# A change to a kernel

A Trainium2 kernel in Tile for eight cores. Each change is traced through the code before it is run; then its result is given, and at the end why.

## The inputs

From the reference program:

~~~python
kernel_name = 'mk_seq_preln_d1_jaxref_r8_167e5a'
~~~

The reference program's inputs, by name, type and shape, before any split over the cores:

~~~text
L0_attn_x: bfloat16 [2, 1024, 128]
L0_attn_Wq: bfloat16 [128, 128]
L0_attn_bq: bfloat16 [128]
L0_attn_Wk: bfloat16 [128, 128]
L0_attn_bk: bfloat16 [128]
L0_attn_Wv: bfloat16 [128, 128]
L0_attn_bv: bfloat16 [128]
L0_attn_Wo: bfloat16 [128, 128]
L0_attn_bo: bfloat16 [128]
L0_attn_rel_emb: bfloat16 [32, 16]
L0_ffn_router_w: bfloat16 [8, 128]
L0_ffn_router_b: bfloat16 [8]
L0_ffn_w1: bfloat16 [8, 128, 512]
L0_ffn_b1: bfloat16 [8, 512]
L0_ffn_w2: bfloat16 [8, 512, 128]
L0_ffn_b2: bfloat16 [8, 128]
L0_ffn_gamma: bfloat16 [128]
L0_ffn_beta: bfloat16 [128]
~~~

## The kernel

This version passes the check below.

~~~python
import math
import numpy as np
import ml_dtypes
from concourse import mybir
import concourse.bass as bass
F32 = mybir.dt.float32
BF = mybir.dt.bfloat16
ACT = mybir.ActivationFunctionType
ALU = mybir.AluOpType
AX = mybir.AxisListType
P = 128
NH = 16
SCALE = 8 ** -0.5
HEADROOM = 10.0
TOP = 60.0
SLOPE = 1.5
EPS = 1e-5
def input_shard_spec():
    return {"L0_attn_x": ("core_a", None, None)}
def _bucket(n):
    n = np.maximum(n, 0)
    large = 16 + (
        np.log(np.maximum(n, 1).astype(np.float32) / np.float32(16)) / math.log(128 / 16) * 16
    ).astype(np.int32)
    return np.where(n < 16, n, np.minimum(large, 31))
def _bf_consts():
    ident = np.eye(P)
    rev = np.eye(P)[::-1]
    blk = np.zeros((P, P))
    for r in range(P):
        if r % 16 < 8:
            blk[r, 16 * (r // 16) + 8] = -SLOPE
    onehot = np.zeros((P, 384))
    for u in range(0, 256):
        onehot[_bucket(np.array(255 - u)), u] += 1.0
        onehot[31, u] -= 1.0
    return np.concatenate([ident, rev, blk, onehot], 1).astype(ml_dtypes.bfloat16)
def _sel_table():
    p = np.arange(P)
    t = np.zeros((8, P, 16), np.float32)
    for r in range(8):
        j = r % 4
        for v in (1, 2, 3):
            t[r, :, 2 * (v - 1)] = j >= v
            t[r, :, 2 * (v - 1) + 1] = j < v
        t[r, :, 6] = -1.0 if j == 0 else 0.0
    t[:, :, 8] = (p % 16 == 8) | (p % 16 == 9)
    t[:, :, 9] = p % 32 < 16
    t[:, :, 10] = p % 32 >= 16
    return t.reshape(8 * P, 16)
def kernel(tc, ins, outs):
    nc = tc.nc
    x = ins["L0_attn_x"]
    out = outs[0]
    bfc_d = nc.inline_tensor(_bf_consts(), name="bfc")
    sel_d = nc.inline_tensor(_sel_table(), name="selc")
    with tc.sbuf_pool(name="sb", bufs=1) as sb, tc.sbuf_pool(name="wk", bufs=4) as wk, \
            tc.psum_pool(name="ps", bufs=1) as ps, \
            tc.tile_pool(name="dr", bufs=1, space=bass.MemoryType.DRAM) as dr, tc.manual_schedule():
        def stile(dt=F32):
            return ps.tile([P, 1024 if dt == F32 else 2048], dt, name="S" if dt == F32 else "Sb", tag="S", bufs=3)
        def mtile(dt=F32):
            return ps.tile([P, 512 if dt == F32 else 1024], dt, name="m" if dt == F32 else "mb", tag="m")
        T = nc.tensor.transpose
        vec, act, pool = nc.vector, nc.scalar, nc.gpsimd
        def mm(o, l, r, start=False):
            nc.tensor.matmul(o, lhsT=l, rhs=r, start=start, stop=True, skip_group_check=True)
        xt = [sb.tile([P, 4, P], BF, name="xt%d" % h) for h in range(2)]
        xv = x[0].rearrange("(t p) d -> p t d", p=P)
        def xload(e, h, k):
            e.dma_start(out=xt[h][:, 2 * k:2 * k + 2, :], in_=xv[:, 4 * h + 2 * k:4 * h + 2 * k + 2, :])
        bfc = sb.tile([P, 384 + 384], BF, name="bfc_s")
        wqk = sb.tile([P, 4, P], BF, name="wqk")
        bq0 = sb.tile([1, P], BF, name="bq0")
        emb = sb.tile([32, NH], BF, name="emb")
        act.preload_act_table_set("natural_log_exp_and_others")
        xload(nc.sync, 1, 0)
        xload(act, 1, 1)
        xload(nc.sync, 0, 0)
        xload(act, 0, 1)
        nc.sync.dma_start(out=bfc[:, 0:384], in_=bfc_d[:, 0:384])
        act.dma_start(out=wqk[:, 0, :], in_=ins["L0_attn_Wk"][:, :])
        nc.sync.dma_start(out=wqk[:, 1, :], in_=ins["L0_attn_Wq"][:, :])
        act.dma_start(out=emb[:], in_=ins["L0_attn_rel_emb"][:, :])
        nc.sync.dma_start(out=bfc[:, 384:768], in_=bfc_d[:, 384:768])
        nc.sync.dma_start(out=bq0[:], in_=ins["L0_attn_bq"].rearrange("(o d) -> o d", o=1))
        PE, SP, POOL = mybir.EngineType.PE, mybir.EngineType.SP, mybir.EngineType.Pool
        wz = sb.tile([P, 2], BF, name="wz")
        vec.memset(wz[:], 0.0)
        pid = nc.partition_id(engines=[PE, SP, POOL])
        j = nc.snap(pid % 4, engines=[PE, SP, POOL])
        names = ["B4", "B3", "V2", "V3", "B1", "V1", "A0", "B0", "B2"]
        slot = {n: i for i, n in enumerate(names)}
        kbq = {"B4": 3 - j, "B3": 4 - j, "B2": 5 - j, "B1": 6 - j, "B0": 7 - j, "V2": 1 - ((j + 4) // 6),
               "V3": (j + 1) // 4, "V1": (j + 2) % 3, "A0": j}
        kof = {n: nc.snap(kbq[n] * P, engines=[PE]) for n in names}
        eps_ = ps.tile([P, 512], F32, name="eps_", tag="O")
        mm(eps_[0:2, 510:512], wz[:], wz[:], start=True)
        sel = sb.tile([P, 16], F32, name="sel")
        nc.sync.dma_start(out=sel[:], in_=sel_d[bass.ds(pid * P, P), :])
        nc.sync.dma_start(out=wqk[:, 2, :], in_=ins["L0_attn_Wv"][:, :])
        ident = bfc[:, 0:128]
        rev = bfc[:, 128:256]
        blk = bfc[:, 256:384]
        onehot = bfc[0:32, 384:768]
        epsb = sb.tile([P, 2], F32, name="epsb")
        vec.memset(epsb[:, 0:1], EPS)
        vec.memset(epsb[:, 1:2], 1e-20)
        wT = sb.tile([P, 2, 2, 8, 16], BF, name="wT")
        vec.memset(wT[:], 0.0)
        bqrow = sb.tile([1, NH, 16], BF, name="bqrow")
        vec.memset(bqrow[:], 0.0)
        vec.memset(bqrow[:, :, 8:9], HEADROOM)
        ones = sb.tile([P, 256], BF, name="ones")
        vec.memset(ones[:], 1.0)
        zmp = sb.tile([P, 2, 8, 16], BF, name="zmp")
        pool.memset(zmp[:], 0.0)
        V = sb.tile([P, 9, NH, 9], BF, name="V")
        pool.memset(V[:, :, :, 8:9], 1.0)
        er = sb.tile([NH, 384], BF, name="er")
        pool.memset(er[:, 256:384], 0.0)
        crow = sb.tile([P, 6, P], BF, name="crow")
        pool.memset(crow[:], 0.0)
        W = stile(BF)
        wsq = sb.tile([P, 2, P], BF, name="wsq")
        wTk = wT[:, 0].rearrange("p c h d -> p (c h d)")
        embp = sb.tile([32, NH], BF, name="embp")
        LB = sb.tile([P, 2, P], BF, name="LB")
        wn = sb.tile([P, 2], F32, name="wn")
        xna = sb.tile([P, 8, P], BF, name="xna")
        xnf = xna[:].rearrange("p t d -> p (t d)")
        st = [sb.tile([P, 4, 6], F32, name="st%d" % h) for h in range(2)]
        mv = [sb.tile([P, 4, 2], F32, name="mv%d" % h) for h in range(2)]
        lv = [sb.tile([P, 4], F32, name="lv%d" % h) for h in range(2)]
        rs = [sb.tile([P, 4], F32, name="rs%d" % h) for h in range(2)]
        nmr = [sb.tile([P, 4], F32, name="nmr%d" % h) for h in range(2)]
        def stats(h, ts):
            for t in ts:
                vec.bn_stats(out=st[h][:, t, :], in_=xt[h][:, t, :])
        def aggr(h):
            for t in range(4):
                vec.bn_aggr(out=mv[h][:, t, :], in_=st[h][:, t, :])
        def rstd(h):
            act.activation(lv[h][:], mv[h][:, :, 1], ACT.Ln, bias=epsb[:, 0:1])
            act.activation(rs[h][:], lv[h][:], ACT.Exp, scale=-0.5)
        def nm(h):
            vec.scalar_tensor_tensor(out=nmr[h][:], in0=mv[h][:, :, 0], scalar=-1.0, in1=rs[h][:], op0=ALU.mult,
                                     op1=ALU.mult)
        def apply_v(h, t):
            vec.tensor_scalar(out=xna[:, 4 * h + t, :], in0=xt[h][:, t, :], scalar1=mv[h][:, t, 0:1],
                              scalar2=rs[h][:, t:t + 1], op0=ALU.subtract, op1=ALU.mult)
        def apply_s(h, t):
            act.activation(xna[:, 4 * h + t, :], xt[h][:, t, :], ACT.Identity, scale=rs[h][:, t:t + 1],
                           bias=nmr[h][:, t:t + 1])
        Qps = mtile()
        Qv = Qps[:].rearrange("p (c x q) -> p c x q", c=2, x=2)
        xTq = [sb.tile([P, P], BF, name="xTq%d" % h) for h in range(2)]
        QM = sb.tile([P, 2, 2, 2, P], BF, name="QM")
        absq = sb.tile([P, 2, 2, P], BF, name="absq")
        def qproj(h):
            for c in range(2):
                mm(Qv[:, c, h], wT[:, 1, c].rearrange("p h d -> p (h d)"), xTq[h][:])
        def qshift(h):
            for c in range(2):
                mm(Qv[:, c, h], LB[:, c, :], absq[:, h, c])
        stats(1, range(4))
        aggr(1)
        stats(0, range(4))
        rstd(1)
        T(W[:, 0:P], wqk[:, 0, :], ident)
        act.activation(wT[:, 0, :, :, 0:8], W[:, 0:P].rearrange("p (c h d) -> p c h d", c=2, d=8), ACT.Copy)
        nm(1)
        aggr(0)
        pool.tensor_tensor(out=wsq[:].rearrange("p c m -> p (c m)"), in0=wTk, in1=wTk, op=ALU.mult)
        pool.tensor_copy(out=embp[:].rearrange("b (g c l) -> b g c l", g=4, c=2),
                         in_=emb[:].rearrange("b (c g l) -> b g c l", c=2, g=4))
        pool.tensor_copy(out=bqrow[:, :, 0:8], in_=bq0[:].rearrange("o (h d) -> o h d", d=8))
        apply_s(1, 0)
        apply_v(1, 1)
        apply_v(1, 2)
        apply_v(1, 3)
        rstd(0)
        T(W[:, P:2 * P], wqk[:, 1, :], ident)
        act.activation(wT[:, 1, :, :, 0:8], W[:, P:2 * P].rearrange("p (c h d) -> p c h d", c=2, d=8), ACT.Copy)
        nm(0)
        for c in range(2):
            mm(eps_[:, 384 + c:385 + c], wsq[:, c, :], ones[:, 0:1], start=True)
        act.activation(wn[:], eps_[:, 384:386], ACT.Ln, bias=epsb[:, 1:2])
        act.activation(wn[:], wn[:], ACT.Exp, scale=0.5)
        for c in range(2):
            pool.tensor_scalar(out=LB[:, c, :], in0=blk, scalar1=wn[:, c:c + 1], scalar2=None, op0=ALU.mult)
        for c in range(2):
            mm(Qv[:, c], bqrow[:].rearrange("o h d -> o (h d)")[:, c * P:(c + 1) * P], ones[0:1, 0:256], start=(c == 0))
        apply_v(0, 0)
        apply_v(0, 1)
        apply_v(0, 2)
        T(W[:, 3 * P:4 * P], xnf[:, bass.ds(kof["B0"], P)], rev)
        act.activation(xTq[1][:], W[:, 3 * P:4 * P], ACT.Copy)
        apply_s(0, 3)
        qproj(1)
        mm(eps_[0:NH, 0:384], embp[:], onehot, start=True)
        act.activation(absq[:, 1], Qv[:, :, 1], ACT.Abs)
        K = sb.tile([P, 2, 9 * P], BF, name="K")
        xT = sb.tile([P, 9 * P], BF, name="xT")
        wvT = sb.tile([P, P], BF, name="wvT")
        xps = stile(BF)
        def tslot(n):
            T(xps[:, slot[n] * P:(slot[n] + 1) * P], xnf[:, bass.ds(kof[n], P)], ident)
        def kproj(ps_, s0, s1):
            for c in range(2):
                mm(ps_[:, c], wT[:, 0, c].rearrange("p h d -> p (h d)"), xT[:, s0 * P:s1 * P], start=True)
        def qmask_v(h, l):
            vec.tensor_scalar(out=QM[:, h, l], in0=Qv[:, :, h], scalar1=sel[:, 9 + l:10 + l], scalar2=None, op0=ALU.mult)
        def kevac(dst0, dst1, src):
            vec.tensor_scalar(out=K[:, :, dst0 * P:dst1 * P], in0=src, scalar1=sel[:, 8:9], scalar2=None, op0=ALU.add)
        tslot("B4")
        T(xps[:, 9 * P:10 * P], xnf[:, bass.ds(kof["A0"], P)], rev)
        for n in names[1:5]:
            tslot(n)
        act.activation(xT[:, 0:P], xps[:, 0:P], ACT.Copy)
        vec.tensor_copy(out=xTq[0][:], in_=xps[:, 9 * P:10 * P])
        vec.tensor_copy(out=xT[:, P:5 * P], in_=xps[:, P:5 * P])
        qshift(1)
        k0 = stile()
        k0v = k0[:, 0:256].rearrange("p (c n) -> p c n", c=2)
        kproj(k0v, 0, 1)
        qproj(0)
        act.activation(er[:, 0:256], eps_[0:NH, 0:256], ACT.Exp, scale=SCALE)
        act.activation(K[:, :, 0:P], k0v, ACT.Identity, bias=sel[:, 8:9])
        act.activation(absq[:, 0], Qv[:, :, 0], ACT.Abs)
        qmask_v(1, 0)
        act.activation(QM[:, 1, 1], Qv[:, :, 1], ACT.Copy, scale=sel[:, 10:11])
        for n in names[5:9]:
            tslot(n)
        T(xps[:, 10 * P:11 * P], wqk[:, 2, :], ident)
        vec.tensor_copy(out=wvT[:], in_=xps[:, 10 * P:11 * P])
        vec.tensor_copy(out=xT[:, 5 * P:9 * P], in_=xps[:, 5 * P:9 * P])
        Ss, Ps = {}, {}
        def qslot(n, g, c):
            if n[0] == "B":
                return QM[32 * g:32 * g + 32, 1, :, c, :]
            if n[0] == "V":
                return QV[32 * g:32 * g + 32, int(n[1]) - 1, :, c, :]
            return QA[32 * g:32 * g + 32, :, c, :]
        def S_(i, split=False):
            n = names[i]
            Ss[i] = [stile(), stile()]
            order = [(c, g) for c in range(2) for g in range(4)]
            if split:
                order = [(c, g) for hp in range(2) for c in range(2) for g in (2 * hp, 2 * hp + 1)]
            for c, g in order:
                mm(Ss[i][g // 2][:, (g % 2) * 512 + c * 256:(g % 2) * 512 + (c + 1) * 256],
                   K[32 * g:32 * g + 32, c, i * P:(i + 1) * P], qslot(n, g, c), start=(c == 0))
        def exp_(i, hp):
            Pt = wk.tile([P, 8, P], BF, name="Pt")
            act.activation(Pt[:].rearrange("p h q -> p (h q)"), Ss[i][hp][:], ACT.Exp)
            Ps[i, hp] = Pt
        def mul_(i, hp):
            n = names[i]
            if n == "V1":
                e = EV[:, hp * 8:hp * 8 + 8, :]
            elif n == "B1":
                e = E[:, hp * 8:hp * 8 + 8, 0:128]
            else:
                e = E[:, hp * 8:hp * 8 + 8, 128:256]
            Pm = wk.tile([P, 8, P], BF, name="Pm")
            vec.tensor_tensor(out=Pm[:], in0=Ps[i, hp][:], in1=e, op=ALU.mult)
            Ps[i, hp] = Pm
        first = [True]
        def PV(i, hp):
            n = names[i]
            for k in range(8):
                gi, c, l = k // 4, (k // 2) % 2, k % 2
                h = c * 8 + (hp * 2 + gi) * 2 + l
                if n[0] == "V":
                    o_ap, rhs = O[:, :, h, :], VV[:, int(n[1]) - 1, h, :, :]
                else:
                    o_ap, rhs = O[:, 0 if n[0] == "A" else 1, h, :], V[:, i, h, :]
                mm(o_ap, Ps[i, hp][:, k, :], rhs, start=first[0])
                first[0] = False
        S_(0)
        exp_(0, 0)
        exp_(0, 1)
        qshift(0)
        er_d = dr.tile([NH, 640], BF, name="er_d")
        nc.sync.dma_start(out=er_d[:, 0:384], in_=er[:])
        nc.sync.dma_start(out=er_d[:, 384:640], in_=ones[0:NH, :])
        E = sb.tile([P, NH, 256], BF, name="E")
        EV = sb.tile([P, NH, P], BF, name="EV")
        er_ap = er_d[:, :]
        far = nc.snap(384 - ((j + 3) // 4) * 384, engines=[SP])
        for q4 in range(4):
            nc.sync.dma_start(
                out=E[:, q4 * 4:q4 * 4 + 4, :],
                in_=bass.AP(tensor=er_ap.tensor, offset=er_ap.offset + q4 * 4 * 640,
                            ap=[[1, P], [640, 4], [1, 256]]))
        k1 = stile()
        k1v = k1[:].rearrange("p (c n) -> p c n", c=2)
        kproj(k1v, 1, 5)
        kevac(1, 2, k1v[:, :, 0:P])
        def vproj(ps_, s0, s1):
            for s in range(s0, s1):
                mm(ps_[:, (s - s0) * P:(s - s0 + 1) * P], xT[:, s * P:(s + 1) * P], wvT[:], start=(s == s0))
        def vevac(ps_, s0, s1):
            vec.tensor_copy(out=V[:, s0:s1, :, 0:8],
                            in_=ps_[:, 0:(s1 - s0) * P].rearrange("p (s h d) -> p s h d", s=s1 - s0, d=8))
        va = ps.tile([P, 512], F32, name="va", tag="O")
        vproj(va, 0, 4)
        VV = sb.tile([P, 3, NH, 2, 9], BF, name="VV")
        QV = sb.tile([P, 3, 2, 2, P], BF, name="QV")
        QMf = QM[:].rearrange("p x l c q -> p (x l c q)")
        def vv(v):
            for y in range(2):
                pool.tensor_scalar(out=VV[:, v - 1, :, y, :], in0=V[:, slot["V%d" % v]],
                                   scalar1=sel[:, 2 * (v - 1) + y:2 * (v - 1) + y + 1], scalar2=None, op0=ALU.mult)
        def qv_(v):
            isb = 1 - (j + 4 - v) // 4
            pool.tensor_copy(out=QV[:, v - 1].rearrange("p l c q -> p (l c q)"), in_=QMf[:, bass.ds(isb * 512, 512)])
        qmask_v(0, 0)
        qmask_v(0, 1)
        vevac(va, 0, 4)
        O = ps.tile([P, 2, NH, 9], F32, name="O", tag="O")
        qv_(2)
        vv(2)
        qv_(3)
        vv(3)
        kevac(2, 5, k1v[:, :, P:512])
        nc.sync.dma_start(out=EV[:], in_=bass.AP(tensor=er_ap.tensor, offset=er_ap.offset + far,
                                                ap=[[1, P], [640, NH], [1, P]]))
        nc.sync.dma_start(out=wqk[:, 3, :], in_=ins["L0_attn_Wo"][:, :])
        bvc = sb.tile([P, 1], BF, name="bvc")
        nc.sync.dma_start(out=bvc[:], in_=ins["L0_attn_bv"].rearrange("(p o) -> p o", o=1))
        xr = sb.tile([P, 2, P], BF, name="xr")
        nc.sync.dma_start(out=xr[:, 0, :], in_=x[0, bass.ds(j * P, P), :])
        nc.sync.dma_start(out=xr[:, 1, :], in_=x[0, bass.ds((7 - j) * P, P), :])
        nc.sync.dma_start(out=crow[0:1, 0, :], in_=ins["L0_attn_bo"].rearrange("(o d) -> o d", o=1))
        nc.sync.dma_start(out=crow[0:1, 1, :], in_=ins["L0_ffn_b2"][0:1, :])
        nc.sync.dma_start(out=crow[0:1, 2:6, :].rearrange("o f d -> o (f d)"), in_=ins["L0_ffn_b1"][0:1, :])
        w1 = sb.tile([P, 512], BF, name="w1")
        nc.sync.dma_start(out=w1[:], in_=ins["L0_ffn_w1"][0])
        w2 = sb.tile([P, 4, P], BF, name="w2")
        nc.sync.dma_start(out=w2[:], in_=ins["L0_ffn_w2"][0].rearrange("(f p) d -> p f d", p=P))
        gb = sb.tile([P, 2, P], BF, name="gb")
        nc.sync.dma_start(out=gb[:, 0, :], in_=ins["L0_ffn_gamma"][:].partition_broadcast(P))
        nc.sync.dma_start(out=gb[:, 1, :], in_=ins["L0_ffn_beta"][:].partition_broadcast(P))
        S_(1, split=True)
        PV(0, 0)
        PV(0, 1)
        exp_(1, 0)
        exp_(1, 1)
        k2 = stile()
        k2v = k2[:].rearrange("p (c n) -> p c n", c=2)
        kproj(k2v, 5, 9)
        vb = mtile()
        vproj(vb, 4, 8)
        vevac(vb, 4, 8)
        qv_(1)
        vv(1)
        S_(2, split=True)
        PV(1, 0)
        PV(1, 1)
        exp_(2, 0)
        exp_(2, 1)
        kevac(5, 9, k2v)
        vc = mtile()
        vproj(vc, 8, 9)
        vevac(vc, 8, 9)
        zm = sb.tile([P, NH], F32, name="zm")
        def zmax(g):
            S = mtile()
            for i in range(4):
                c, l = i // 2, i % 2
                mm(S[:, i * P:(i + 1) * P], QM[32 * g:32 * g + 32, 0, l, c, :],
                   K[32 * g:32 * g + 32, c, slot["A0"] * P:(slot["A0"] + 1) * P], start=(i == 0))
            vec.tensor_reduce(out=zm[:, g * 4:(g + 1) * 4], in_=S[:].rearrange("p (h k) -> p h k", h=4),
                              op=ALU.max, axis=AX.X)
        S_(3)
        PV(2, 0)
        zmax(0)
        PV(2, 1)
        exp_(3, 0)
        exp_(3, 1)
        zmax(1)
        S_(4)
        zmax(2)
        PV(3, 0)
        zmax(3)
        PV(3, 1)
        exp_(4, 0)
        mul_(4, 0)
        exp_(4, 1)
        vec.tensor_scalar(out=zmp[:, :, :, 9].rearrange("p c (g l) -> p g c l", g=4),
                          in0=zm[:].rearrange("p (g c l) -> p g c l", g=4, c=2),
                          scalar1=TOP, scalar2=sel[:, 6:7], op0=ALU.subtract, op1=ALU.mult)
        mul_(4, 1)
        S_(5)
        PV(4, 0)
        zt = mtile()
        ztv = zt[:, 0:256].rearrange("p (c q) -> p c q", c=2)
        for c in range(2):
            mm(ztv[:, c], zmp[:, c].rearrange("p h d -> p (h d)"), ident, start=(c == 0))
        PV(4, 1)
        QA = sb.tile([P, 2, 2, P], BF, name="QA")
        for l in range(2):
            vec.scalar_tensor_tensor(out=QA[:, l], in0=ztv, scalar=sel[:, 9 + l:10 + l], in1=QM[:, 0, l],
                                     op0=ALU.mult, op1=ALU.add)
        exp_(5, 0)
        mul_(5, 0)
        exp_(5, 1)
        mul_(5, 1)
        S_(6)
        PV(5, 0)
        bvw = sb.tile([P, P], BF, name="bvw")
        pool.tensor_copy(out=bvw[:], in_=bvc[:].to_broadcast([P, P]))
        wops = mtile(BF)
        T(wops[:, 0:P], wqk[:, 3, :], ident)
        woT = sb.tile([P, P], BF, name="woT")
        PV(5, 1)
        exp_(6, 0)
        vec.tensor_copy(out=woT[:], in_=wops[:, 0:P])
        mul_(6, 0)
        exp_(6, 1)
        mul_(6, 1)
        S_(7)
        PV(6, 0)
        PV(6, 1)
        res = sb.tile([P, 2, P], BF, name="res")
        ms, rr, tbs, xbs, hTs, zs = {}, {}, {}, {}, {}, {}
        def t_norm(xx, t1):
            rl = wk.tile([P, NH], F32, name="rl")
            vec.reciprocal(out=rl[:], in_=O[:, xx, :, 8])
            on = wk.tile([P, NH, 8], BF, name="on")
            vec.tensor_tensor(out=on[:], in0=O[:, xx, :, 0:8], in1=rl[:].unsqueeze(2).to_broadcast([P, NH, 8]),
                              op=ALU.mult)
            T(t1, on[:].rearrange("p h d -> p (h d)"), rev)
        def t_apconst(xx, ap_):
            mm(ap_, ones[:, 0:P], crow[:, 0], start=True)
            mm(ap_, ident, xr[:, xx, :])
            mm(ap_, bvw[:], woT[:])
        def t_ypconst(yp):
            mm(yp, ones[:, 0:P], crow[:, 1], start=True)
        def t_wo(xx, t1, ap_):
            onT = wk.tile([P, P], BF, name="onT")
            vec.tensor_copy(out=onT[:], in_=t1)
            mm(ap_, onT[:], woT[:])
        def t_stats(src, k):
            s6 = wk.tile([P, 6], F32, name="s6")
            vec.bn_stats(out=s6[:], in_=src)
            m2 = wk.tile([P, 2], F32, name="m2")
            vec.bn_aggr(out=m2[:], in_=s6[:])
            ms[k] = m2
        def t_rstd(k):
            lg = wk.tile([P, 1], F32, name="lg")
            act.activation(lg[:], ms[k][:, 1:2], ACT.Ln, bias=epsb[:, 0:1])
            r = wk.tile([P, 1], F32, name="r")
            act.activation(r[:], lg[:], ACT.Exp, scale=-0.5)
            rr[k] = r
        def t_t(xx, ap_, t2, k):
            tb = wk.tile([P, P], BF, name="tb")
            vec.tensor_scalar(out=tb[:], in0=ap_, scalar1=ms[k][:, 0:1], scalar2=rr[k][:], op0=ALU.subtract,
                              op1=ALU.mult)
            T(t2, tb[:], ident)
        def t_xb(xx, ap_):
            xb = wk.tile([P, P], F32, name="xb")
            vec.tensor_tensor(out=xb[:], in0=ap_, in1=gb[:, 1, :], op=ALU.add)
            xbs[xx] = xb
        def t_hconst(hp_):
            for f in range(4):
                mm(hp_[:, (f // 2) * 512 + (f % 2) * P:(f // 2) * 512 + (f % 2 + 1) * P], crow[:, 2 + f], ones[:, 0:P],
                   start=(f % 2 == 0))
        def t_ffn1(xx, t2, hp_):
            tT = wk.tile([P, P], BF, name="tT")
            vec.tensor_copy(out=tT[:], in_=t2)
            for f in range(4):
                mm(hp_[:, (f // 2) * 512 + (f % 2) * P:(f // 2) * 512 + (f % 2 + 1) * P], w1[:, f * P:(f + 1) * P],
                   tT[:])
            return tT
        def t_relu(xx, hp_, scalar):
            hT = wk.tile([P, 4, P], BF, name="hT")
            for u in range(2):
                src = hp_[:, u * 512:u * 512 + 256]
                dst = hT[:, 2 * u:2 * u + 2, :].rearrange("p f q -> p (f q)")
                if scalar and u == 0:
                    act.activation(dst, src, ACT.Relu)
                else:
                    vec.tensor_scalar(out=dst, in0=src, scalar1=0.0, scalar2=None, op0=ALU.max)
            hTs[xx] = hT
        def t_ffn2(xx, yp, tT):
            mm(yp, tT[:], ident)
            for f in range(4):
                mm(yp, hTs[xx][:, f, :], w2[:, f, :])
        def t_z(xx, yp, k):
            z = wk.tile([P, P], F32, name="z")
            vec.scalar_tensor_tensor(out=z[:], in0=yp, scalar=ms[k][:, 0:1], in1=gb[:, 0, :], op0=ALU.subtract,
                                     op1=ALU.mult)
            zs[xx] = z
        def t_res(xx, k):
            vec.scalar_tensor_tensor(out=res[:, xx, :], in0=zs[xx][:], scalar=rr[k][:], in1=xbs[xx][:], op0=ALU.mult,
                                     op1=ALU.add)
        mA = mtile()
        t1A, t2A = mA[:, 0:64].bitcast(BF), mA[:, 64:128].bitcast(BF)
        apA, ypA = mA[:, 128:256], mA[:, 256:384]
        exp_(7, 0)
        t_norm(0, t1A)
        S_(8)
        mul_(7, 0)
        t_apconst(0, apA)
        t_wo(0, t1A, apA)
        exp_(7, 1)
        t_stats(apA, "a0")
        mul_(7, 1)
        PV(7, 0)
        PV(7, 1)
        exp_(8, 0)
        t_rstd("a0")
        exp_(8, 1)
        t_t(0, apA, t2A, "a0")
        PV(8, 0)
        hpA = stile()
        t_hconst(hpA)
        tTA = t_ffn1(0, t2A, hpA)
        t_xb(0, apA)
        PV(8, 1)
        TB = stile(BF)
        t_norm(1, TB[:, 0:P])
        AB = stile()
        apB, ypB = AB[:, 0:P], AB[:, 512:512 + P]
        t_apconst(1, apB)
        t_ypconst(ypB)
        t_relu(0, hpA, True)
        t_ypconst(ypA)
        t_wo(1, TB[:, 0:P], apB)
        t_ffn2(0, ypA, tTA)
        t_stats(apB, "a1")
        t_rstd("a1")
        t_stats(ypA, "b0")
        hpB = stile()
        t_hconst(hpB)
        t_t(1, apB, TB[:, P:2 * P], "a1")
        t_rstd("b0")
        t_z(0, ypA, "b0")
        tTB = t_ffn1(1, TB[:, P:2 * P], hpB)
        t_res(0, "b0")
        t_relu(1, hpB, True)
        t_xb(1, apB)
        t_ffn2(1, ypB, tTB)
        t_stats(ypB, "b1")
        t_rstd("b1")
        t_z(1, ypB, "b1")
        t_res(1, "b1")
        every = sb.tile([P, 8, 2 * P], BF, name="every")
        with tc.collective(replica_groups=[list(range(8))], shared_outs=[every[:]], sems=1) as cc:
            (recv,) = cc.sems
            cc.remote_dma_broadcast_einops(every[:], res[:].rearrange("p x d -> p (x d)"), remote_sem=recv,
                                           repeat="R p f -> S p R f")
            cc.wait_inc(recv, 16, acquire=[every[:]])
        ev = every[:].rearrange("p (b j) (x d) -> p b j x d", b=2, x=2)
        engs = [nc.sync, nc.scalar]
        for b in range(2):
            engs[b].dma_start(out=out[b, 0:512, :].rearrange("(j p) d -> p j d", p=P), in_=ev[:, b, :, 0, :])
        for jj in range(4):
            engs[jj % 2].dma_start(out=out[:, (7 - jj) * P:(8 - jj) * P, :].rearrange("b p d -> p b d"),
                                   in_=ev[:, :, jj, 1, :])
~~~

## The check

Each version is built for the chip and then run in the instruction-level simulator with its race detector on. The run must end, and the outputs must be finite and agree with the reference within bounds. A version can fail by a data race, a semaphore race, a deadlock, NaN or inf, wrong values, a read of memory that it has not written, or a refusal by the build. The simulator fills memory that was never written with NaN and refuses most reads of bytes that still belong to an earlier tile. Tile gives a tile its slot at its first write; tiles of one tag take their slots in the order in which the code first writes them, while other ready work may be reordered; a deadlock over slots is found when the kernel is built. The race detector takes semaphore waits and drains, with what follows from them, as order. Queue order serves between TensorE's matmuls and transposes, except in the row-tile case below; on another engine it does not order a compute instruction's write after an earlier compute instruction's read, whatever the distance. It also counts as data races, when nothing orders them, two engines on one PSUM bank and 32-partition quadrant, reads included; two matmuls from different row tiles of one tiling mode into one bank and quadrant; and two Pool instructions in which different Q7 cores both read or both write the same 16 partitions, the cores being counted from each operand's start partition. A wait on an engine's compute instruction covers its earlier compute instructions. Most reads of SBUF or PSUM bytes last written under another tensor's name are refused, padding included.

## Change 1, to the kernel above

~~~diff
--- before.py
+++ after.py
@@ -3,6 +3,7 @@
 import ml_dtypes
 from concourse import mybir
 import concourse.bass as bass
+from concourse.libnrt import PhysicalAddress, get_dma_mask_from_physical, logical_to_physical_core_id
 F32 = mybir.dt.float32
 BF = mybir.dt.bfloat16
 ACT = mybir.ActivationFunctionType
@@ -548,16 +549,25 @@
         t_rstd("b1")
         t_z(1, ypB, "b1")
         t_res(1, "b1")
-        every = sb.tile([P, 8, 2 * P], BF, name="every")
-        with tc.collective(replica_groups=[list(range(8))], shared_outs=[every[:]], sems=1) as cc:
-            (recv,) = cc.sems
-            cc.remote_dma_broadcast_einops(every[:], res[:].rearrange("p x d -> p (x d)"), remote_sem=recv,
-                                           repeat="R p f -> S p R f")
-            cc.wait_inc(recv, 16, acquire=[every[:]])
-        ev = every[:].rearrange("p (b j) (x d) -> p b j x d", b=2, x=2)
-        engs = [nc.sync, nc.scalar]
-        for b in range(2):
-            engs[b].dma_start(out=out[b, 0:512, :].rearrange("(j p) d -> p j d", p=P), in_=ev[:, b, :, 0, :])
-        for jj in range(4):
-            engs[jj % 2].dma_start(out=out[:, (7 - jj) * P:(8 - jj) * P, :].rearrange("b p d -> p b d"),
-                                   in_=ev[:, :, jj, 1, :])
+        y_d = nc.dram_tensor("y_gather", [2, 1024, P], BF)
+        res_d = y_d[:, :, :]
+        with tc.collective(replica_groups=[list(range(8))], shared_outs=[res_d], sems=2) as cc:
+            for arm in tc.SwitchCoreId([mybir.EngineType.Pool]):
+                rank = arm.logical % 8
+                node = arm.node_id_4
+                total = 0
+                for r in range(8):
+                    src = logical_to_physical_core_id(arm.logical - rank + r, node)
+                    dst = logical_to_physical_core_id(arm.logical - rank, node)
+                    mask = get_dma_mask_from_physical(src, dst)
+                    total += mask.bit_count()
+                    if r == rank:
+                        mine, peer = mask, PhysicalAddress.from_phys(dst, node_id=node)
+                for xx in (0, 1):
+                    row = (rank % 4 if xx == 0 else 7 - rank % 4) * P
+                    cc.remote_dma(res_d[rank // 4, row:row + P, :], res[:, xx, :], remote_sem=cc.sems[xx],
+                                  pid=peer.pnc, routing_id=peer.rid, dma_engine_mask=mine)
+                    if rank == 0:
+                        cc.wait_inc(cc.sems[xx], total, acquire=[res_d[:, 512 * xx:512 * (xx + 1), :]])
+        for xx in (0, 1):
+            nc.sync.dma_start(out=out[:, 512 * xx:512 * (xx + 1), :], in_=res_d[:, 512 * xx:512 * (xx + 1), :])
~~~

### Trace

1. The diff, hunk by hunk.
 - Import hunk: adds `PhysicalAddress`, `get_dma_mask_from_physical` and `logical_to_physical_core_id`.
 - Tail hunk, removed: the SBUF tile `every` (8 × 256 BF, 4096 bytes a partition), one semaphore `recv`, the broadcast, the wait for 16, and six output DMAs.
 - Tail hunk, added: the DRAM tensor `y_gather` of [2, 1024, 128] BF with view `res_d`; two semaphores `cc.sems[0]` and `cc.sems[1]`; a switch over core ids on Pool; two `cc.remote_dma` calls per core; a wait under `if rank == 0`; and two output DMAs on `nc.sync`.
 - No PSUM bank or pool tag changes. SBUF use falls by 4096 bytes a partition.

2. Does the row mapping cover the output? `row = (rank % 4 if xx == 0 else 7 - rank % 4) * P`, with batch `rank // 4`.
 - Rank 0: batch 0, rows 0–127 for xx=0 and 896–1023 for xx=1.
 - Rank 3: batch 0, rows 384–511 and 512–639.
 - Rank 5: batch 1, rows 128–255 and 768–895.
 - Rank 7: batch 1, rows 384–511 and 512–639.
 The xx=0 pieces tile 0–511 of both batches, and the xx=1 pieces tile 512–1023. The removed DMAs placed `ev[:, b, j, 0]` at j*128 and `ev[:, :, jj, 1]` at (7-jj)*128, which are the same positions. Shapes agree: [128, 128] from `res[:, xx, :]` to [128, 128] rows. No two senders share a byte, so values at the destination are right.

3. Are the dtypes legal? `res` and `y_gather` are both BF, so the remote copy casts nothing. The old output DMAs took BF from `every` on SP and Activation, and the new ones take BF from `res_d` on SP, so the output side keeps its dtype pair. No operand is in PSUM.

4. Are `mine` and `peer` always bound? The loop over r in 0..7 meets `r == rank` exactly once, since `rank = arm.logical % 8`. For rank 0 this is on the first trip, for rank 5 on the sixth, and for rank 7 on the last. Afterwards `peer` is always built from `dst`, computed from `arm.logical - rank`, the group's core 0. So every core, rank 0 included, sends to rank 0 and to nobody else.

5. Can the wait count be missed? `total` sums the bit counts of the eight masks, one per source r to core 0. Each sender passes its own mask as `dma_engine_mask=mine`, so if one increment arrives per engine selected, eight arrivals give exactly `total`. The Trainium skill's DMA page describes a completion semaphore as counting the engines that finish, which fits a bit count. How `remote_dma` posts its remote increments is not in the printed lines. The old count of 16 belonged to a broadcast with its own choice of engines, so it need not equal `total`; the sum is recomputed from the masks used. No shortfall is shown.

6. Could different increments satisfy one wait? xx=0 transfers raise only `cc.sems[0]`, and xx=1 only `cc.sems[1]`. Each wait asks for the sum from all eight senders, so one sender's later transfer cannot fill the count for another's earlier one. Rank 0 issues its own xx=0 transfer before its `wait_inc` for it, and no other rank has a `wait_inc` before its sends. No circular wait appears.

7. Is rank 0's output read ordered? Its `wait_inc(..., acquire=[res_d[:, 512 * xx:512 * (xx + 1), :]])` covers both halves, and `nc.sync.dma_start(out=out[...], in_=res_d[...])` reads the same regions afterwards. The acquire names the bytes on which SP's dependency rests. The source `res` is written by the two `t_res` calls before the collective and by nothing after it, so its late reading by the DMA engines does no damage.

8. Who writes `res_d` on ranks 1–7? The final loop stands outside the arm and outside `if rank == 0`:
 `for xx in (0, 1): nc.sync.dma_start(out=out[...], in_=res_d[...])`.
 It runs on all eight cores. By step 4 every transfer has core 0 as its peer. On rank 5, for example, the two transfers land in core 0's `y_gather`; rank 5's own copy receives nothing. No local DMA writes it, and the `dram_tensor` line gives it no initial data.

9. Might the eight cores see one `y_gather`? `remote_dma` takes a destination core through `pid=peer.pnc` and `routing_id=peer.rid`, and the same Python view `res_d` is used on all; that is per-core addressing. `shared_outs` lists the view for the collective, as it listed the per-core SBUF tile `every` before. Nothing printed aliases the eight copies. Even were they one buffer, ranks 1–7 have no wait before reading.

10. What do those reads give? Never-written memory holds NaN in the simulator. Ranks 1–7 copy 2 × 1024 × 128 elements of it straight into `out`. The removed version broadcast to every core, with `wait_inc(recv, 16, ...)` on every core, so all eight held a full result. That property is gone. Whether the check compares the output of every core or only of core 0 is not in the printed lines.

11. Ranking. The row mapping, counts, semaphores and rank 0's ordering hold. The fault is on ranks 1–7: an unconditional copy from a buffer that only core 0 receives. It holds on every schedule and is met at the last DMAs. A copy of NaN-filled DRAM should show as non-finite output rather than a race or a hang. A pass remains quite possible if only core 0's output counts; the line that would carry it is the acquire under `if rank == 0`. The forecast is NaN in the outputs.

Verdict before the run: it produces NaN or inf (chance of passing: 42 in 100).

### Result

The version produced NaN or inf.

~~~text
concourse.bass_interp.WorkerFailure: Worker process crashed during simulation: 3 (exit code 1), 4 (exit code 1), 6 (exit code 1), 7 (exit code 1), 8 (exit code 1)
Worker 3 raised bass_rust.NonfiniteError: y_gather has 131072 nan elements, 100%
(The other workers' errors are in this exception's `raised`, and on stderr.)
~~~

## Trying a fix

Steps 8 and 10 found it: worker 3's y_gather is 100% NaN, and 131072 elements are one half, 2 × 512 × 128. Every `peer` is core 0, while all cores copy out. Each core must receive all sixteen pieces and wait, as all eight held the result before.

~~~diff
--- before.py
+++ after.py
@@ -559,15 +559,15 @@
                 for r in range(8):
                     src = logical_to_physical_core_id(arm.logical - rank + r, node)
-                    dst = logical_to_physical_core_id(arm.logical - rank, node)
-                    mask = get_dma_mask_from_physical(src, dst)
-                    total += mask.bit_count()
-                    if r == rank:
-                        mine, peer = mask, PhysicalAddress.from_phys(dst, node_id=node)
+                    own = logical_to_physical_core_id(arm.logical, node)
+                    total += get_dma_mask_from_physical(src, own).bit_count()
                 for xx in (0, 1):
                     row = (rank % 4 if xx == 0 else 7 - rank % 4) * P
-                    cc.remote_dma(res_d[rank // 4, row:row + P, :], res[:, xx, :], remote_sem=cc.sems[xx],
-                                  pid=peer.pnc, routing_id=peer.rid, dma_engine_mask=mine)
-                    if rank == 0:
-                        cc.wait_inc(cc.sems[xx], total, acquire=[res_d[:, 512 * xx:512 * (xx + 1), :]])
+                    for r in range(8):
+                        dst = logical_to_physical_core_id(arm.logical - rank + r, node)
+                        peer = PhysicalAddress.from_phys(dst, node_id=node)
+                        cc.remote_dma(res_d[rank // 4, row:row + P, :], res[:, xx, :], remote_sem=cc.sems[xx],
+                                      pid=peer.pnc, routing_id=peer.rid,
+                                      dma_engine_mask=get_dma_mask_from_physical(own, dst))
+                    cc.wait_inc(cc.sems[xx], total, acquire=[res_d[:, 512 * xx:512 * (xx + 1), :]])
         for xx in (0, 1):
             nc.sync.dma_start(out=out[:, 512 * xx:512 * (xx + 1), :], in_=res_d[:, 512 * xx:512 * (xx + 1), :])
~~~

Each receiver now gets eight pieces per half, and its total sums exactly the masks those eight senders use toward it, so both output DMAs read filled rows on every core. The direct gather through DRAM stays. New risks are sixteen remote transfers per core, masks toward cores other than 0, and totals that may differ between arms, where the join pads. Repeated sends name one local view, which may add waits or be refused. A pass is somewhat likelier than not. Chance of passing: 60 in 100.

The patched version passed the check.

The run confirms that sixteen pieces reach every core's `y_gather` and that the masks and totals agree; it was not run on a chip. The patch cures the fault and gives up the gather to core 0 alone: sixteen sends per core instead of two. "Each core must receive all sixteen pieces" goes beyond the message, which only forbids the unwritten read; output DMAs on rank 0 alone were not tried.

## Why change 1 failed

The deciding rule is the check's: never-written memory holds NaN. Any count waited for after the join is padded on the other cores' arms and brings no data. Before the change, the broadcast filled `every` on all eight cores.

On a chip, not run, those cores would copy leftover DRAM bytes into `out`, while core 0's result is unaffected.

The trace in hindsight. Step 8 decided it. Step 9's "ranks 1–7 have no wait before reading" is false: a dependent after the join waits for the largest total, and the join pads the other arms, so a wait exists but brings no data. Step 11's "a pass remains quite possible if only core 0's output counts" is false: the run failed on `y_gather` itself, whichever outputs are compared. For the same reason step 11's "should show as non-finite output" and step 10's copy "straight into `out`" miss the place: the message reports the NaN in the source. The 100% NaN agrees with step 9's reading of one `y_gather` per core. The recounts of rows, 4096 bytes and six DMAs hold, and the passing run bears out step 5's sum of mask bits.

To carry over. When a broadcast to all cores becomes a gather to one, list every core that still runs the later reads of the destination and find who writes that buffer there, even if only one core's output matters.
